# A change to a kernel

A Trainium2 kernel in raw Bass. Each change is traced through the code before it is run; then its result is given, and at the end why.

## The inputs

From the reference program:

~~~python
kernel_name = 'mk_seq_preln_d1_jaxref_r8_d2c7a4'
_drawn_inputs = setup_inputs
def setup_inputs(seed: int=0):
    np.random.seed(seed)
    _w = jnp.asarray
    def _L0_attn_setup():
        import jax, jax.numpy as jnp
        import numpy as np
        key = jax.random.key(seed)
        kx, kt = jax.random.split(key)
        b, n, d = (4, 512, 128)
        x = jax.random.normal(kx, (b, n, d), dtype=jnp.float32)
        t = jax.random.normal(kt, (n, d), dtype=jnp.float32)
        return {'x': x, 't': t}
    _L0_attn_in = _L0_attn_setup()
    def _L0_ffn_setup():
        import jax, jax.numpy as jnp
        import numpy as np
        D = 128
        N_EXP = 8
        TOP_K = 1
        key = jax.random.key(seed)
        ks = jax.random.split(key, 7)
        s = 0.02
        return {'x': jax.random.normal(ks[0], (4, 256, D), jnp.float32), 'gate_w': jax.random.normal(ks[1], (D, N_EXP), jnp.float32) * s, 'gate_b': jnp.zeros((N_EXP,), jnp.float32), 'w1': jax.random.normal(ks[2], (N_EXP, D, 4 * D), jnp.float32) * s, 'b1': jnp.zeros((N_EXP, 4 * D), jnp.float32), 'w2': jax.random.normal(ks[3], (N_EXP, 4 * D, D), jnp.float32) * s, 'b2': jnp.zeros((N_EXP, D), jnp.float32)}
    _L0_ffn_in = _L0_ffn_setup()
    _d = {'L0_attn_x': _L0_attn_in['x'], 'L0_attn_t': _L0_attn_in['t'], 'L0_ffn_gate_w': _L0_ffn_in['gate_w'], 'L0_ffn_gate_b': _L0_ffn_in['gate_b'], 'L0_ffn_w1': _L0_ffn_in['w1'], 'L0_ffn_b1': _L0_ffn_in['b1'], 'L0_ffn_w2': _L0_ffn_in['w2'], 'L0_ffn_b2': _L0_ffn_in['b2']}
    _x0 = _d['L0_attn_x']
    _d['L0_attn_x'] = jax.random.normal(jax.random.fold_in(jax.random.key(seed), 1), (4, 512, 128), dtype=_x0.dtype)
    del _x0
    return _d
def setup_inputs(seed=0):
    import zlib
    import numpy as np
    out = dict(_drawn_inputs(seed))
    spreads = {'L0_ffn_gate_b': (0.0, 0.8), 'L0_ffn_b1': (0.0, 0.8), 'L0_ffn_b2': (0.0, 2.0)}
    factors = {'L0_ffn_gate_w': 8.0, 'L0_ffn_w1': 8.0, 'L0_ffn_w2': 8.0}
    for name, (base, spread) in spreads.items():
        noise = np.random.default_rng([zlib.crc32(name.encode()), seed]).standard_normal(out[name].shape)
        drawn = base * np.exp(spread * noise) if base else spread * noise
        out[name] = jnp.asarray(drawn.astype(out[name].dtype))
    for name, factor in factors.items():
        out[name] = (out[name] * factor).astype(out[name].dtype)
    return out
~~~

## The kernel

This version passes the check below. Parts that the changes do not touch are left out, as marked.

~~~python
from contextlib import ExitStack
import concourse.bass as bass
from concourse import mybir
P = 128
ALU = mybir.AluOpType
ACT = mybir.ActivationFunctionType
F32 = mybir.dt.float32
I32 = mybir.dt.int32
U32 = mybir.dt.uint32
AX_X = mybir.AxisListType.X
B, N, D = 4, 512, 128
BLK = 2
S = N // BLK // P
KT = N // 2 // P
G = BLK * B * S
NE = 8
FF = 512
C = FF // P
TILES = G + NE - 1
EPS = 1e-5
ROW = D + 4
RSTD, NMR, WGT, TOK = D, D + 1, D + 2, D + 3
REGION = B * N + P
BLANK = NE * REGION
HG = G // BLK
CH = BLK * S
NOB = 4
def full_tiles(chunks):
    return -(-(chunks * B * P - NE * (P - 1)) // P)
PHASES = ((3, full_tiles(3)), (CH, TILES - full_tiles(3)))
WARM = 9
ON_ACT = (2, 3, 4, 4)
ON_ACT2 = 2
CORE = G + NE // 2
M_ID, M_RANK, M_ALT, M_PICK, M_CARRY = 0, P, 2 * P, 2 * P + 2, 2 * P + 2 + NE * B
M_IOTA = M_CARRY + NE * (B + 1)
M_REG = M_IOTA + 1
M_SEED = M_REG + NE
M_FIRST = M_SEED + NE
M_COLS = M_FIRST + NE
def build(nc, x, taps, gate_w, gate_b, w1, b1, w2, b2, fwd, inv, misc, tok, out):
    with ExitStack() as ctx:
        def sb(name, shape, dt=F32):
            return ctx.enter_context(nc.sbuf_tensor(name, shape, dt))
        def sem(name):
            return ctx.enter_context(nc.semaphore(name))
# ... lines 47 to 50 left out
        inv_sb = sb("inv_sb", [P, KT, 2, S, P])
        misc_sb = sb("misc_sb", [P, M_COLS])
        ones_sb = sb("ones_sb", [P, P])
        tok_sb = sb("tok_sb", [P, G], I32)
        gw_sb = sb("gw_sb", [P, NE])
        gb_sb = sb("gb_sb", [P, NE])
        w1_sb = sb("w1_sb", [P, NE, FF])
        w2_sb = sb("w2_sb", [P, NE, C, D])
        b1_sb = sb("b1_sb", [P, NE, C])
        b2_sb = sb("b2_sb", [P, NE, D])
        st = sb("st", [P, G, 6])
        mv = sb("mv", [P, G, 2])
        var = sb("var", [P, G])
        half = sb("half", [P, G])
        rstd = sb("rstd", [P, G])
# ... lines 66 to 79 left out
        NP = len(PHASES)
# ... lines 81 to 87 left out
        slot = sb("slot", [P, G], U32)
        cmp = sb("cmp", [P, NP, 4, NE])
        ecnt = sb("ecnt", [P, NP, 2])
        eidx = sb("eidx", [P, NP], I32)
        usedi = sb("usedi", [P, 1], I32)
        tfirst = sb("tfirst", [P, NP], I32)
        blank = sb("blank", [P, ROW])
        xs = sb("xs", [P, TILES, ROW])
        xsn = sb("xsn", [P, 4, D])
        xsT = sb("xsT", [P, 4, P])
        wst = sb("wst", [P, 4, C, P])
        hT = sb("hT", [P, 2, C, P])
        yb = sb("yb", [P, 2, D])
        ob = sb("ob", [P, NOB, D])
        ib = sb("ib", [P, NOB, 1], U32)
        warm = sb("warm", [P, 2])
        ps = ctx.enter_context(nc.psum_tensor("ps", [P, 8, 512], F32))
        scratch = nc.dram_tensor("scratch", [BLANK + P, ROW], F32)
        x_in = [[sem(f"x_in{k}{h}") for h in range(2)] for k in range(BLK)]
        t_in, inv_in, misc_in, tok_in = (sem(n) for n in ("t_in", "inv_in", "misc_in", "tok_in"))
        fwd_in = [sem(f"fwd_in{kt}") for kt in range(KT)]
        gate_in, w1_in, w2_in, b1_in, b2_in = (sem(n) for n in ("gate_in", "w1_in", "w2_in", "b1_in", "b2_in"))
        dve_step = sem("dve_step")
        ones_set = sem("ones_set")
        half_set = sem("half_set")
        blank_set = sem("blank_set")
        free_row, bn_done, seeded = sem("free_row"), sem("bn_done"), sem("seeded")
        var_done, rstd_done, nmr_done = sem("var_done"), sem("rstd_done"), sem("nmr_done")
        xn_act, xn_dve = sem("xn_act"), sem("xn_dve")
        t_spec, t_copied, k0_done, alt_done, k1_done = (sem(n) for n in ("t_spec", "t_copied", "k0_done", "alt_done", "k1_done"))
        x_spec, prods, y_conv = sem("x_spec"), sem("prods"), sem("y_conv")
        y_spec = [sem(f"y_spec{kt}") for kt in range(KT)]
        sums = sem("sums")
        tok_set = sem("tok_set")
        xt_psum, xt_done, logits = sem("xt_psum"), sem("xt_done"), sem("logits")
        df_done, ex_done, oh_done, cum_done, ranked = (sem(n) for n in ("df_done", "ex_done", "oh_done", "cum_done", "ranked"))
        free_done, blanks_out, tfirst_done = sem("free_done"), sem("blanks_out"), sem("tfirst_done")
        eidx_done, slot_done = sem("eidx_done"), sem("slot_done")
        rows_out = [sem(f"rows_out{i}") for i in range(NP)]
        xs_in = [sem(f"xs_in{n}") for n in range(TILES)]
        xsn_done, xsT_psum, xsT_done = sem("xsn_done"), sem("xsT_psum"), sem("xsT_done")
        wst_done, h_psum, h_done = sem("wst_done"), sem("h_psum"), sem("h_done")
        y_psum, yb_done, o_done = sem("y_psum"), sem("yb_done"), sem("o_done")
        o_out = [sem(f"o_out{n}") for n in range(NOB)]
        xng = xn.rearrange("p k s b d -> p (k s b) d")
        ident = misc_sb[:, M_ID:M_ID + P]
        rank_w = misc_sb[:, M_RANK:M_RANK + P]
        alt, nalt = misc_sb[:, M_ALT:M_ALT + 1], misc_sb[:, M_ALT + 1:M_ALT + 2]
# ... lines 136 to 144 left out
        def x_group(g):
            k, s, b = g // HG, g // B % S, g % B
            return x_sb[:, k, b, s, :]
        def load_groups(n):
            return [n // 2 * HG + s * B + n % 2 * 2 + b for s in range(S) for b in range(2)]
        def x_normalized(eng, n):
            eng.wait_ge(xn_act, sum(ON_ACT[:n]))
            eng.wait_ge(xn_dve, sum(4 - a for a in ON_ACT[:n]))
        def halves(a, k, h):
            return a.rearrange("p (k s h b) -> p k h s b", k=BLK, s=S, h=2)[:, k, h]
        def flat(a):
            return a.rearrange("p e g -> p (e g)")
        def by_group(a):
            return a.rearrange("p e g -> p g e")
        def all_e(a):
            return a.unsqueeze(1).to_broadcast([P, NE, B])
        def blank_tails(eng, experts):
            eng.wait_ge(free_done, 1)
            for e in experts:
                r = eng.value_load(freei[0:1, e:e + 1], min_val=0, max_val=BLANK - P)
                eng.dma_start(scratch[bass.ds(r, P), :], blank[:]).then_inc(blanks_out, 16)
        def phase_of(t):
            i = 0
            while t >= PHASES[i][1]:
                t -= PHASES[i][1]
                i += 1
            return i, t
        def load_tile(eng, t):
            i, n = phase_of(t)
            if n == 0:
                eng.wait_ge(tfirst_done, i + 1)
                eng.wait_ge(rows_out[i], 16 * B * (PHASES[i][0] - (PHASES[i - 1][0] if i else 0)))
                if i == NP - 1:
                    eng.wait_ge(blanks_out, 16 * (NE + 1))
            r = eng.value_load(tfirst[n:n + 1, i:i + 1], min_val=0, max_val=BLANK)
            eng.dma_start(xs[:, t, :], scratch[bass.ds(r, P), :]).then_inc(xs_in[t], 16)
        def all_tiles(eng, step, ahead, behind=0):
            for t in range(-ahead, CORE - ahead):
                if t == CORE - ahead - 1:
                    eng.wait_ge(eidx_done, NP)
                    used = eng.value_load(usedi[0:1, 0:1], min_val=0, max_val=PHASES[-1][1])
                step(t, CORE)
            with eng.If(used > CORE - TILES + PHASES[-1][1]):
                for t in range(CORE - ahead, TILES + behind):
                    step(t, TILES)
            with eng.Else():
                for t in range(CORE - ahead, CORE + behind):
                    step(t, CORE)
        def expert_of(eng, t):
            i, n = phase_of(t)
            if n == 0:
                eng.wait_ge(eidx_done, i + 1)
            return eng.value_load(eidx[n:n + 1, i:i + 1], min_val=0, max_val=NE - 1)
        block = ctx.enter_context(nc.Block())
        @block.sync
        def _(sp):
            xv = x.rearrange("b (k p s) d -> k p b (s d)", k=BLK, s=S)
            def load_x(k, h):
                sp.dma_start(x_sb[:, k, 2 * h:2 * h + 2].rearrange("p b s d -> p b (s d)"),
                             xv[k, :, 2 * h:2 * h + 2, :]).then_inc(x_in[k][h], 16)
            load_x(0, 0)
            for kt in range(KT):
                n = S * 2 * P
                sp.dma_start(fwd_sb[:, kt].rearrange("p b c d -> p (b c d)"), fwd[:, kt * n:(kt + 1) * n]
                             ).then_inc(fwd_in[kt], 16)
            load_x(0, 1)
            load_x(1, 0)
            load_x(1, 1)
            sp.dma_start(inv_sb.rearrange("p a b c d -> p (a b c d)"), inv).then_inc(inv_in, 16)
            sp.dma_start(tok_sb[:], tok).then_inc(tok_in, 16)
            sp.dma_start(gw_sb[:], gate_w).then_inc(gate_in, 16)
            sp.dma_start(gb_sb[0:1, :], gate_b.partition_broadcast(1)).then_inc(gate_in, 16)
            sp.dma_start(b1_sb[:], b1.rearrange("e (p c) -> p e c", c=C)).then_inc(b1_in, 16)
            sp.dma_start(b2_sb.rearrange("p e d -> p (e d)"),
                          b2.rearrange("e d -> (e d)").partition_broadcast(P)).then_inc(b2_in, 16)
            sp.dma_start(w1_sb[:], w1.rearrange("e d f -> d e f")).then_inc(w1_in, 16)
            sp.dma_start(w2_sb.rearrange("p e c d -> p e (c d)"),
                         w2.rearrange("e (p c) d -> p e (c d)", c=C)).then_inc(w2_in, 16)
            sp.wait_ge(blank_set, 2)
            sp.dma_start(scratch[BLANK:BLANK + P, :], blank[:]).then_inc(blanks_out, 16)
            blank_tails(sp, range(2))
            def step(t, end):
                load_tile(sp, t)
            all_tiles(sp, step, 0)
        @block.scalar
        def _(act):
            act.dma_start(t_sb.rearrange("p k s d -> p k (s d)"),
                          taps.rearrange("(k p s) d -> p k (s d)", k=BLK, s=S)).then_inc(t_in, 16)
            act.dma_start(misc_sb[:], misc).then_inc(misc_in, 16)
            act.wait_ge(half_set, 1)
            nc.scalar.activation(warm[:, 1:2], half[:, 0:1], ACT.Identity)
            def normalize(src, g, scale, bias):
                nc.scalar.activation(xng[:, g, :], src, ACT.Identity, bias=bias, scale=scale).then_inc(xn_act, 1)
            for n in range(2 * BLK):
                act.wait_ge(nmr_done, n + 1)
                for g in load_groups(n)[:ON_ACT[n]]:
                    normalize(x_group(g), g, rstd[:, g:g + 1], nmr[:, g:g + 1])
                if n == 0:
                    for kt in range(KT):
                        act.wait_ge(t_spec, kt + 1)
                        nc.scalar.activation(ts[:, kt].rearrange("p k r d -> p (k r d)"), ps[:, 6 + kt, :],
                                             ACT.Copy).then_inc(t_copied, 1)
                if n == 1:
                    for kt in range(KT):
                        act.wait_ge(t_copied, kt + 1)
                        nc.scalar.activation(k0i[:, kt, 0, :], ts[:, kt, 0, 1, :], ACT.Copy, scale=-1.0).then_inc(k0_done, 1)
                        nc.scalar.activation(k0i[:, kt, 1, :], ts[:, kt, 0, 1, :], ACT.Copy).then_inc(k0_done, 1)
                    act.wait_ge(misc_in, 16)
                    for kt in range(KT):
                        nc.scalar.activation(t_alt[:, kt, 0:2, :], ts[:, kt, 0], ACT.Copy, scale=alt).then_inc(alt_done, 1)
                        nc.scalar.activation(t_alt[:, kt, 2, :], ts[:, kt, 0, 0, :], ACT.Copy, scale=nalt).then_inc(alt_done, 1)
            def gate_exp(c):
                act.wait_ge(df_done, c + 1)
                nc.scalar.activation(flat(ex[:, c]), flat(df[:, c]), ACT.Exp).then_inc(ex_done, 1)
            act.wait_ge(x_spec, 3 * BLK * KT)
            for c in range(CH):
                act.wait_ge(nmr_done, 2 * BLK + c + 1)
                for g in range(B * c, B * c + ON_ACT2):
                    normalize(rows[:, g, 0:D], g, rows[:, g, RSTD:RSTD + 1], rows[:, g, NMR:NMR + 1])
                if c >= 1:
                    gate_exp(c - 1)
                act.wait_ge(xt_psum, c + 1)
                nc.scalar.activation(xT[:, B * c:B * c + B, :].rearrange("p g d -> p (g d)"),
                                     ps[:, CH + c % 2, :], ACT.Copy).then_inc(xt_done, 1)
            gate_exp(CH - 1)
            nc.scalar.activation(warm[:, 0:1], half[:, 0:1], ACT.Gelu)
            act.wait_ge(blank_set, 2)
            blank_tails(act, range(2, NE))
            act.wait_ge(b1_in, 16)
            def step(t, end):
                par = t % 2
                e = expert_of(act, t)
                act.wait_ge(h_psum, t + 1)
                if t >= 2:
                    act.wait_ge(y_psum, t - 1)
                for c in range(C):
                    nc.scalar.activation(hT[:, par, c, :], ps[:, 2 + par, c * P:(c + 1) * P], ACT.Gelu,
                                         bias=b1_sb[:, bass.ds(e, 1), c]).then_inc(h_done, 1)
            all_tiles(act, step, 0)
        @block.gpsimd
        def _(pool):
            nc.gpsimd.memset(ones_sb[:], 1.0).then_inc(ones_set, 1)
            nc.gpsimd.memset(half[:], -0.5).then_inc(half_set, 1)
            nc.gpsimd.memset(blank[:, 0:TOK], 0.0).then_inc(blank_set, 1)
            nc.gpsimd.memset(blank.bitcast(I32)[:, TOK:TOK + 1], B * N).then_inc(blank_set, 1)
            pool.wait_ge(half_set, 1)
            def inv_sqrt(n, r, v, w, mr):
                pool.wait_ge(var_done, n + 1)
                nc.gpsimd.tensor_tensor(r, v, w, ALU.pow).then_inc(rstd_done, 1)
                pool.wait_ge(rstd_done, n + 1)
                nc.gpsimd.tensor_tensor(mr, mr, r, ALU.mult).then_inc(nmr_done, 1)
            for n in range(2 * BLK):
                inv_sqrt(n, *(halves(a, n // 2, n % 2) for a in (rstd, var, half, nmr)))
            for kt in range(KT):
                pool.wait_ge(alt_done, 2 * kt + 2)
                nc.gpsimd.tensor_tensor(k1r[:, kt, :], ts[:, kt, 1, 0, :], t_alt[:, kt, 1, :], ALU.subtract).then_inc(k1_done, 1)
                nc.gpsimd.tensor_tensor(k1i[:, kt, 0, :], t_alt[:, kt, 2, :], ts[:, kt, 1, 1, :], ALU.subtract).then_inc(k1_done, 1)
                nc.gpsimd.tensor_tensor(k1i[:, kt, 1, :], t_alt[:, kt, 0, :], ts[:, kt, 1, 1, :], ALU.add).then_inc(k1_done, 1)
            pool.wait_ge(tok_in, 16)
            nc.gpsimd.tensor_copy(rows.bitcast(I32)[:, :, TOK], tok_sb[:]).then_inc(tok_set, 1)
            for n, (kt, term) in enumerate(((0, 0), (1, 0), (0, 1), (1, 1))):
                pool.wait_ge(prods, n + 1)
                nc.gpsimd.tensor_tensor(ya[:, kt, term], pr[:, kt, term, 0], pr[:, kt, term, 1], ALU.add
                                        ).then_inc(sums if term else y_spec[kt], 1)
            pool.wait_ge(prods, 5)
            nc.gpsimd.tensor_tensor(pr[:, 0, 2, 0], pr[:, 0, 2, 0], pr[:, 0, 2, 1], ALU.add).then_inc(sums, 1)
            pool.wait_ge(sums, 3)
            nc.gpsimd.tensor_tensor(ya[:, 0, 1], ya[:, 0, 1], pr[:, 0, 2, 0], ALU.add).then_inc(y_spec[0], 1)
            def scatter(g):
                phase = sum(g // B >= c for c, _ in PHASES)
                nc.gpsimd.indirect_dma_start(
                    out=scratch.ap(), out_offset=bass.IndirectOffsetOnAxis(ap=slot[:, g:g + 1], axis=0),
                    in_=rows[:, g, :], in_offset=None).then_inc(rows_out[phase], 16)
            def inv_sqrt_x1(c):
                g0, g1 = B * c, B * c + B
                inv_sqrt(2 * BLK + c, rows[:, g0:g1, RSTD], var[:, g0:g1], half[:, g0:g1], rows[:, g0:g1, NMR])
            inv_sqrt_x1(0)
            inv_sqrt_x1(1)
            inv_sqrt_x1(2)
            pool.wait_ge(tok_set, 1)
            for g in range(G):
                if g % B == 0:
                    pool.wait_ge(slot_done, g // B + 1)
                if g == B // 2:
                    inv_sqrt_x1(3)
                scatter(g)
            def result(t, end):
                pool.wait_ge(o_done, t + 1)
                nc.gpsimd.indirect_dma_start(
                    out=out, out_offset=bass.IndirectOffsetOnAxis(ap=ib[:, t % NOB, :], axis=0),
                    in_=ob[:, t % NOB, :], in_offset=None, bounds_check=B * N - 1, oob_is_err=False
                ).then_inc(o_out[t % NOB], 16)
                if t == end - 1:
                    for n in range(NOB):
                        pool.wait_ge(o_out[n], 16 * len(range(n, end, NOB)))
            all_tiles(pool, result, 0)
        @block.vector
        def _(dve):
            done = [0]
            def link(ins):
                done[0] += 1
                ins.then_inc(dve_step, 1)
                dve.wait_ge(dve_step, done[0])
            def bn(groups, src):
                for g in groups:
                    last = nc.vector.bn_stats(st[:, g, :], src(g))
                return last
            def aggregate(groups, part, mr):
                for g in groups:
                    last = nc.vector.bn_aggr(mv[:, g, :], st[:, g, :])
                link(last)
                nc.vector.tensor_scalar(mr, part(mv[:, :, 0]), -1.0, None, ALU.mult)
                nc.vector.tensor_scalar(part(var), part(mv[:, :, 1]), EPS, None, ALU.add).then_inc(var_done, 1)
            def normalize(g, src, r):
                nc.vector.tensor_scalar(xng[:, g, :], src, mv[:, g, 0:1], r, ALU.subtract, ALU.mult).then_inc(xn_dve, 1)
            def stats_x(n):
                def part(a):
                    return halves(a, n // 2, n % 2)
                dve.wait_ge(x_in[n // 2][n % 2], 16)
                link(bn(load_groups(n), x_group))
                aggregate(load_groups(n), part, part(nmr))
            def normalize_x(n):
                dve.wait_ge(rstd_done, n + 1)
                for g in load_groups(n)[ON_ACT[n]:]:
                    normalize(g, x_group(g), rstd[:, g:g + 1])
# ... lines 370 to 374 left out
            stats_x(3)
            def times(kt, term, b0=0, b1=B):
                if term == 2:
                    spec = ps[:, 4 + 2 * kt:6 + 2 * kt, :]
                else:
                    spec = ps[:, b0 + kt, :].rearrange("p (r n) -> p r n", r=2)
                spec = spec.rearrange("p r (b d) -> p r b d", d=D)
                re = k1r[:, kt] if term == 1 else ts[:, kt, 0, 0, :]
                im = k1i[:, kt] if term == 1 else k0i[:, kt]
                to = pr[:, kt, term, :, :, b0 * D:b1 * D].rearrange("p n r (b d) -> p n r b d", d=D)
                nc.vector.tensor_tensor(to[:, 0], spec, re.unsqueeze(1).unsqueeze(1).to_broadcast([P, 2, b1 - b0, D]), ALU.mult)
                return nc.vector.tensor_tensor(to[:, 1], spec[:, ::-1], im.unsqueeze(2).to_broadcast([P, 2, b1 - b0, D]),
                                               ALU.mult)
            for h in range(2):
                for kt in range(KT):
# ... lines 390 to 392 left out
                    if h:
                        last.then_inc(prods, 1)
                    if h and kt == 0:
                        dve.wait_ge(k1_done, 3)
# ... lines 397 to 405 left out
            def last_spectrum():
                dve.wait_ge(prods, 6)
                link(nc.vector.tensor_tensor(pr[:, 1, 2, 0], pr[:, 1, 2, 0], pr[:, 1, 2, 1], ALU.add))
                dve.wait_ge(sums, 2)
                nc.vector.tensor_tensor(ya[:, 1, 1], ya[:, 1, 1], pr[:, 1, 2, 0], ALU.add).then_inc(y_spec[1], 1)
            def make_x1(c):
                k, s = c // S, c % S
                dve.wait_ge(y_conv, c + 1)
                link(nc.vector.tensor_tensor(rows[:, B * c:B * c + B, 0:D], x_sb[:, k, :, s, :],
                                             ps[:, c, :].rearrange("p (b d) -> p b d", d=D), ALU.add))
                bn(range(B * c, B * c + B), lambda g: rows[:, g, 0:D]).then_inc(bn_done, 1)
            def stats_x1(c):
                g0 = B * c
                dve.wait_ge(bn_done, c + 1)
                aggregate(range(g0, g0 + B), lambda a: a[:, g0:g0 + B], rows[:, g0:g0 + B, NMR])
            def normalize_x1(c):
                dve.wait_ge(rstd_done, 2 * BLK + c + 1)
                for g in range(B * c + ON_ACT2, B * c + B):
                    normalize(g, rows[:, g, 0:D], rows[:, g, RSTD:RSTD + 1])
# ... lines 425 to 438 left out
            def weigh(c):
                dve.wait_ge(ex_done, c + 1)
                link(nc.vector.tensor_reduce(red[:, c, 2], by_group(ex[:, c]), AX_X, ALU.add))
                nc.vector.reciprocal(rows[:, B * c:B * c + B, WGT], red[:, c, 2])
            def place(c):
                dve.wait_ge(ranked, c + 1)
                link(nc.vector.tensor_tensor(pos[:, c], rank_ps[c].rearrange("p (e g) -> p e g", g=B), oh[:, c, :, 1:], ALU.mult))
                link(nc.vector.tensor_reduce(red[:, c, 3], by_group(pos[:, c]), AX_X, ALU.add))
                nc.vector.tensor_copy(slot[:, B * c:B * c + B], red[:, c, 3]).then_inc(slot_done, 1)
            def count(i):
                dve.wait_ge(free_row, i + 1)
                link(nc.vector.tensor_copy(free[:, i], free_ps[i]))
                if i == NP - 1:
                    nc.vector.tensor_copy(freei[0:1, :], free[0:1, i]).then_inc(free_done, 1)
            def plan(i):
                b, br = (base[:, i], base_row[:, i]) if i else (region, tile_row)
                last, n = i == NP - 1, PHASES[i][1]
                end, start, m, taken = (ends[:, i, j] for j in range(4))
                link(nc.vector.tensor_tensor(cnt[:, i], free[:, i], b, ALU.subtract))
                link(nc.vector.tensor_scalar(cnti[:, i, 0], cnt[:, i], float(P - 1 if last else 0), None, ALU.add))
                link(nc.vector.tensor_scalar(cnti[:, i, 1], cnti[:, i, 0], 7, None, ALU.logical_shift_right))
                link(nc.vector.tensor_tensor_scan(end, ones_sb[:, 0:NE], cnti[:, i, 1], 0.0, ALU.mult, ALU.add))
                nc.vector.tensor_scalar(cmp[:, i, 0], end, iota, None, ALU.is_le)
                link(nc.vector.tensor_tensor(start, end, cnti[:, i, 1], ALU.subtract))
                nc.vector.tensor_reduce(ecnt[:, i, 0:1], cmp[:, i, 0], AX_X, ALU.add)
                nc.vector.scalar_tensor_tensor(cmp[:, i, 1], start, iota, cmp[:, i, 0], ALU.is_le, ALU.subtract)
                link(nc.vector.scalar_tensor_tensor(cmp[:, i, 2], start, float(-P), br, ALU.mult, ALU.add))
                if last:
                    nc.vector.tensor_copy(usedi[0:1, :], end[0:1, NE - 1:NE])
                nc.vector.tensor_scalar(eidx[:, i:i + 1], ecnt[:, i, 0:1], float(NE - 1), None, ALU.min).then_inc(eidx_done, 1)
                link(nc.vector.tensor_tensor(cmp[:, i, 3], cmp[:, i, 2], cmp[:, i, 1], ALU.mult))
                link(nc.vector.tensor_reduce(ecnt[:, i, 1:2], cmp[:, i, 3], AX_X, ALU.add))
                nc.vector.tensor_scalar(tfirst[:, i:i + 1], ecnt[:, i, 1:2], float(BLANK), None, ALU.add).then_inc(tfirst_done, 1)
                if not last:
                    link(nc.vector.tensor_scalar(m, start, float(n), None, ALU.min))
                    link(nc.vector.scalar_tensor_tensor(taken, end, float(n), m, ALU.min, ALU.subtract))
                    nc.vector.scalar_tensor_tensor(base[:, i + 1], taken, float(P), b, ALU.mult, ALU.add)
                    link(nc.vector.scalar_tensor_tensor(base_row[:, i + 1], taken, float(P), br, ALU.mult, ALU.add))
# ... lines 477 to 499 left out
            plan(0)
            choose(3)
            weigh(3)
            place(3)
            count(1)
            plan(1)
            dve.wait_ge(w1_in, 16)
            dve.wait_ge(b2_in, 16)
            expert = {}
            def finish(t):
                par = t % NOB
                e = expert[t]
                w = xs[:, t, WGT:WGT + 1]
                nc.vector.scalar_tensor_tensor(yb[:, par % 2, :].unsqueeze(1), b2_sb[:, bass.ds(e, 1), :], w,
                                               xs[:, t, 0:D].unsqueeze(1), ALU.mult, ALU.add).then_inc(yb_done, 1)
                if t >= NOB:
                    dve.wait_ge(o_out[par], 16 * (t // NOB))
                nc.vector.tensor_copy(ib[:, par, :], xs.bitcast(U32)[:, t, TOK:TOK + 1])
                dve.wait_ge(yb_done, t + 1)
                dve.wait_ge(y_psum, t + 1)
                nc.vector.scalar_tensor_tensor(ob[:, par, :], ps[:, 4 + par % 2, 0:D], w, yb[:, par % 2, :],
                                               ALU.mult, ALU.add).then_inc(o_done, 1)
            def hold_w1(u):
                e = expert[u] = expert_of(dve, u)
                if u >= 4:
                    dve.wait_ge(h_psum, u - 3)
                nc.vector.tensor_copy(wst[:, u % 4], w1_sb[:, bass.ds(e, 1), :].rearrange("p e (q c) -> p (e c) q", c=C)
                                      ).then_inc(wst_done, 1)
            def normalize_rows(u):
                dve.wait_ge(xs_in[u], 16)
                if u >= 4:
                    dve.wait_ge(xsT_psum, u - 3)
                nc.vector.tensor_scalar(xsn[:, u % 4, :], xs[:, u, 0:D], xs[:, u, RSTD:RSTD + 1], xs[:, u, NMR:NMR + 1],
                                        ALU.mult, ALU.add).then_inc(xsn_done, 1)
            def transposed(u):
                dve.wait_ge(xsT_psum, u + 1)
                if u >= 4:
                    dve.wait_ge(h_psum, u - 3)
                nc.vector.tensor_copy(xsT[:, u % 4, :], ps[:, u % 2, 0:P]).then_inc(xsT_done, 1)
            def step(t, end):
                if t == -3:
                    for u in range(3):
                        hold_w1(u)
                if 0 <= t < end - 3:
                    hold_w1(t + 3)
                if t == -2:
                    transposed(0)
                    normalize_rows(1)
                else:
                    if t + 3 < end:
                        normalize_rows(t + 3)
                    if 0 <= t + 2 < end:
                        transposed(t + 2)
                if t >= 1:
                    finish(t - 1)
            all_tiles(dve, step, 3, 1)
        @block.tensor
        def _(pe):
            def transform(dst, kt, ri, rhs):
                for s in range(S):
                    last = nc.tensor.matmul(dst, fwd_sb[:, kt, s, ri, :], rhs[s], start=(s == 0), stop=(s == S - 1))
                return last
            pe.wait_ge(ones_set, 1)
            for _ in range(WARM):
                nc.tensor.matmul(ps[:, 0, 0:P], ones_sb[:], ones_sb[:], start=True, stop=True)
            pe.wait_ge(t_in, 16)
            for kt in range(KT):
                pe.wait_ge(fwd_in[kt], 16)
                for k in range(BLK):
                    for ri in range(2):
                        q = (2 * k + ri) * D
                        last = transform(ps[:, 6 + kt, q:q + D], kt, ri, [t_sb[:, k, s, :] for s in range(S)])
                last.then_inc(t_spec, 1)
            for k, b0, b1 in ((0, 0, 2), (0, 2, 4), (1, 0, 4)):
                x_normalized(pe, 2 * k + b1 // 2)
                for kt in range(KT):
                    for ri in range(2):
# ... lines 577 to 580 left out
                        if k and kt:
                            pe.wait_ge(t_copied, ri + 1)
                        transform(to, kt, ri, [xn[:, k, s, b0:b1, :] for s in range(S)]
                                  ).then_inc(x_spec, 1)
            def inverse(c, kt):
                k, s = c // S, c % S
                pe.wait_ge(y_spec[kt], k + 1)
                for ri in range(2):
                    last = nc.tensor.matmul(ps[:, c, :], inv_sb[:, kt, ri, s, :], ya[:, kt, k, ri, :],
                                            start=(kt == 0 and ri == 0), stop=(kt == KT - 1 and ri == 1))
                if kt == KT - 1:
                    last.then_inc(y_conv, 1)
            def transposes(c):
                pe.wait_ge(xn_act, sum(ON_ACT) + ON_ACT2 * (c + 1))
                pe.wait_ge(xn_dve, G - sum(ON_ACT) + (B - ON_ACT2) * (c + 1))
                if c >= 2:
                    pe.wait_ge(xt_done, c - 1)
                for b in range(B):
                    last = nc.tensor.transpose(ps[:, CH + c % 2, b * P:(b + 1) * P], xng[:, B * c + b, :], ident)
                last.then_inc(xt_psum, 1)
            def gate_logits(c):
                lg_v = lg_ps[c].rearrange("p (e g) -> p g e", g=B)
                nc.tensor.matmul(lg_v, ones_sb[0:1, :], gb_sb[0:1, :].unsqueeze(1).to_broadcast([1, B, NE]),
                                 start=True, stop=False)
                pe.wait_ge(xt_done, c + 1)
                for b in range(B):
                    last = nc.tensor.matmul(lg_v[:, b, :], xT[:, B * c + b, :], gw_sb[:], start=False, stop=(b == B - 1))
                last.then_inc(logits, 1)
            def keep_warm(n):
                for _ in range(n):
                    nc.tensor.matmul(ps[:, 7, 0:P], ones_sb[:], ones_sb[:], start=True, stop=True)
            def ranks(c):
                rank_v = rank_ps[c].rearrange("p (e g) -> p e g", g=B)
                pe.wait_ge(oh_done, c + 1)
                nc.tensor.matmul(rank_v, rank_w, oh[:, c, :, 1:], start=True, stop=False)
                pe.wait_ge(cum_done, c + 1)
                nc.tensor.matmul(rank_v, ones_sb[:], cum[:, c, :, 1:], start=False, stop=True).then_inc(ranked, 1)
                for i, (chunks, _) in enumerate(PHASES):
                    if chunks == c + 1:
                        nc.tensor.matmul(free_ps[i], ones_sb[:], cum[:, c, :, B], start=True, stop=True).then_inc(free_row, 1)
            pe.wait_ge(inv_in, 16)
            pe.wait_ge(prods, 4)
            for c in range(3):
                for kt in range(KT):
                    inverse(c, kt)
            pe.wait_ge(misc_in, 16)
            pe.wait_ge(gate_in, 32)
            pe.wait_ge(prods, 6)
            transposes(0)
            inverse(3, 0)
            gate_logits(0)
            inverse(3, 1)
            transposes(1)
            ranks(0)
            gate_logits(1)
            transposes(2)
            keep_warm(9)
            ranks(1)
            gate_logits(2)
            transposes(3)
            keep_warm(6)
            ranks(2)
            gate_logits(3)
            keep_warm(14)
            ranks(3)
            pe.wait_ge(w2_in, 16)
            pe.wait_ge(free_done, 1)
            keep_warm(22)
            def transpose_rows(u):
                pe.wait_ge(xsn_done, u + 1)
                if u >= 2:
                    pe.wait_ge(xsT_done, u - 1)
                nc.tensor.transpose(ps[:, u % 2, 0:P], xsn[:, u % 4, :], ident).then_inc(xsT_psum, 1)
            def hidden(u):
                pe.wait_ge(xsT_done, u + 1)
                pe.wait_ge(wst_done, u + 1)
                if u >= 2:
                    pe.wait_ge(h_done, C * (u - 1))
                for c in range(C):
                    last = nc.tensor.matmul(ps[:, 2 + u % 2, c * P:(c + 1) * P], wst[:, u % 4, c, :], xsT[:, u % 4, :],
                                            start=True, stop=True)
                last.then_inc(h_psum, 1)
            def project(t):
                e = expert_of(pe, t)
                if t >= 2:
                    pe.wait_ge(o_done, t - 1)
                for c in range(C):
                    pe.wait_ge(h_done, C * t + c + 1)
                    last = nc.tensor.matmul(ps[:, 4 + t % 2, 0:D], hT[:, t % 2, c, :], w2_sb[:, bass.ds(e, 1), c, :],
                                            start=(c == 0), stop=(c == C - 1))
                last.then_inc(y_psum, 1)
            def step(t, end):
                if t == -1:
                    hidden(0)
                    transpose_rows(1)
                else:
                    if t + 2 < end:
                        transpose_rows(t + 2)
                    if 0 <= t + 1 < end:
                        hidden(t + 1)
                if t >= 0:
                    project(t)
            all_tiles(pe, step, 2)
_INS = ['L0_attn_x', 'L0_attn_t', 'L0_ffn_gate_w', 'L0_ffn_gate_b', 'L0_ffn_w1', 'L0_ffn_b1', 'L0_ffn_w2', 'L0_ffn_b2']
def _constants(np):
    L = 2 * N // BLK
    k = np.arange(L // 2)
    n = np.arange(N // BLK)
    th = 2 * np.pi * np.outer(n, k + 0.5) / L
    f = np.stack([np.cos(th), -np.sin(th)], 1)
    fwd = f.reshape(P, S, 2, KT, P).transpose(0, 3, 1, 2, 4)
    inv = (f * (2.0 / L)).reshape(P, S, 2, KT, P).transpose(4, 3, 2, 1, 0)
    misc = np.zeros((P, M_COLS))
    misc[:, M_ID:M_ID + P] = np.eye(P)
    misc[:, M_RANK:M_RANK + P] = np.triu(np.ones((P, P)), 1) - 1
    misc[:, M_ALT] = 1 - 2 * (np.arange(P) % 2)
    misc[:, M_ALT + 1] = -misc[:, M_ALT]
    misc[:, M_PICK:M_CARRY] = np.repeat(np.arange(NE, 0, -1), B)
    misc[:, M_CARRY:M_IOTA] = np.tile(np.arange(B + 1) > 0, NE)
    misc[:, M_IOTA] = np.arange(P)
    misc[:, M_REG:M_SEED] = np.arange(NE) * REGION
    misc[:, M_SEED:M_FIRST] = np.arange(NE) * (REGION // P)
    misc[:, M_FIRST:] = np.arange(NE) * REGION - BLANK + P * np.arange(P)[:, None]
    kk, ss, bb = np.meshgrid(np.arange(BLK), np.arange(S), np.arange(B), indexing="ij")
    tok = (bb * N + kk * (N // BLK) + ss).reshape(1, G) + S * np.arange(P)[:, None]
    return (fwd.reshape(P, -1).astype(np.float32), inv.reshape(P, -1).astype(np.float32),
            misc.astype(np.float32), tok.astype(np.int32))
def kernel(**inputs):
# ... lines 709 to 716 left out
    for name, a in named:
        arrays[f"in_{name}_dram"] = a
        args.append(nc.dram_tensor(f"in_{name}_dram", a.shape, _mybir.dt.from_np(a.dtype), kind="ExternalInput").ap())
    out = nc.dram_tensor("out_0_dram", (B * N, D), _mybir.dt.float32, kind="ExternalOutput").ap()
# ... lines 721 to 724 left out
~~~

## The check

Each version is built for the chip and then run in the instruction-level simulator with its race detector on. The run must end, and the outputs must be finite and agree with the reference within bounds. A version can fail by a data race, a semaphore race, a deadlock, NaN or inf, wrong values, a read of memory that it has not written, or a refusal by the build. The simulator fills memory that was never written with NaN and refuses most reads of bytes that still belong to an earlier tile.

## Change 1, to the kernel above

~~~diff
--- before.py
+++ after.py
@@ -24,7 +24,8 @@
 BLANK = NE * REGION
 HG = G // BLK
 CH = BLK * S
-NOB = 4
+NOB = 8
+NW = 6
 def full_tiles(chunks):
     return -(-(chunks * B * P - NE * (P - 1)) // P)
 PHASES = ((3, full_tiles(3)), (CH, TILES - full_tiles(3)))
@@ -54,8 +55,8 @@
         tok_sb = sb("tok_sb", [P, G], I32)
         gw_sb = sb("gw_sb", [P, NE])
         gb_sb = sb("gb_sb", [P, NE])
-        w1_sb = sb("w1_sb", [P, NE, FF])
         w2_sb = sb("w2_sb", [P, NE, C, D])
+        b1_rows = sb("b1_rows", [NE * C, P])
         b1_sb = sb("b1_sb", [P, NE, C])
         b2_sb = sb("b2_sb", [P, NE, D])
         st = sb("st", [P, G, 6])
@@ -95,18 +96,18 @@
         xs = sb("xs", [P, TILES, ROW])
         xsn = sb("xsn", [P, 4, D])
         xsT = sb("xsT", [P, 4, P])
-        wst = sb("wst", [P, 4, C, P])
+        wst = sb("wst", [P, NW, C, P])
         hT = sb("hT", [P, 2, C, P])
-        yb = sb("yb", [P, 2, D])
+        yb = sb("yb", [P, NOB, D])
         ob = sb("ob", [P, NOB, D])
-        ib = sb("ib", [P, NOB, 1], U32)
         warm = sb("warm", [P, 2])
         ps = ctx.enter_context(nc.psum_tensor("ps", [P, 8, 512], F32))
         scratch = nc.dram_tensor("scratch", [BLANK + P, ROW], F32)
         x_in = [[sem(f"x_in{k}{h}") for h in range(2)] for k in range(BLK)]
         t_in, inv_in, misc_in, tok_in = (sem(n) for n in ("t_in", "inv_in", "misc_in", "tok_in"))
         fwd_in = [sem(f"fwd_in{kt}") for kt in range(KT)]
-        gate_in, w1_in, w2_in, b1_in, b2_in = (sem(n) for n in ("gate_in", "w1_in", "w2_in", "b1_in", "b2_in"))
+        gate_in, w2_in, b1_in, b2_in = (sem(n) for n in ("gate_in", "w2_in", "b1_in", "b2_in"))
+        b1_psum, b1_done = sem("b1_psum"), sem("b1_done")
         dve_step = sem("dve_step")
         ones_set = sem("ones_set")
         half_set = sem("half_set")
@@ -126,7 +127,8 @@
         rows_out = [sem(f"rows_out{i}") for i in range(NP)]
         xs_in = [sem(f"xs_in{n}") for n in range(TILES)]
         xsn_done, xsT_psum, xsT_done = sem("xsn_done"), sem("xsT_psum"), sem("xsT_done")
-        wst_done, h_psum, h_done = sem("wst_done"), sem("h_psum"), sem("h_done")
+        wst_in = [sem(f"wst_in{n}") for n in range(NW)]
+        h_psum, h_done = sem("h_psum"), sem("h_done")
         y_psum, yb_done, o_done = sem("y_psum"), sem("yb_done"), sem("o_done")
         o_out = [sem(f"o_out{n}") for n in range(NOB)]
         xng = xn.rearrange("p k s b d -> p (k s b) d")
@@ -178,18 +180,11 @@
                     eng.wait_ge(blanks_out, 16 * (NE + 1))
             r = eng.value_load(tfirst[n:n + 1, i:i + 1], min_val=0, max_val=BLANK)
             eng.dma_start(xs[:, t, :], scratch[bass.ds(r, P), :]).then_inc(xs_in[t], 16)
-        def all_tiles(eng, step, ahead, behind=0):
-            for t in range(-ahead, CORE - ahead):
-                if t == CORE - ahead - 1:
-                    eng.wait_ge(eidx_done, NP)
-                    used = eng.value_load(usedi[0:1, 0:1], min_val=0, max_val=PHASES[-1][1])
-                step(t, CORE)
+        def all_tiles(eng, tiles):
+            tiles(0, CORE)
+            used = eng.value_load(usedi[0:1, 0:1], min_val=0, max_val=PHASES[-1][1])
             with eng.If(used > CORE - TILES + PHASES[-1][1]):
-                for t in range(CORE - ahead, TILES + behind):
-                    step(t, TILES)
-            with eng.Else():
-                for t in range(CORE - ahead, CORE + behind):
-                    step(t, CORE)
+                tiles(CORE, TILES)
         def expert_of(eng, t):
             i, n = phase_of(t)
             if n == 0:
@@ -214,18 +209,23 @@
             sp.dma_start(tok_sb[:], tok).then_inc(tok_in, 16)
             sp.dma_start(gw_sb[:], gate_w).then_inc(gate_in, 16)
             sp.dma_start(gb_sb[0:1, :], gate_b.partition_broadcast(1)).then_inc(gate_in, 16)
-            sp.dma_start(b1_sb[:], b1.rearrange("e (p c) -> p e c", c=C)).then_inc(b1_in, 16)
+            sp.dma_start(b1_rows[:], b1.rearrange("e (c p) -> (e c) p", c=C)).then_inc(b1_in, 16)
             sp.dma_start(b2_sb.rearrange("p e d -> p (e d)"),
                           b2.rearrange("e d -> (e d)").partition_broadcast(P)).then_inc(b2_in, 16)
-            sp.dma_start(w1_sb[:], w1.rearrange("e d f -> d e f")).then_inc(w1_in, 16)
-            sp.dma_start(w2_sb.rearrange("p e c d -> p e (c d)"),
-                         w2.rearrange("e (p c) d -> p e (c d)", c=C)).then_inc(w2_in, 16)
+            sp.dma_start(w2_sb.rearrange("p e c d -> p (e c) d"),
+                         w2.rearrange("e (c p) d -> p (e c) d", c=C)).then_inc(w2_in, 16)
             sp.wait_ge(blank_set, 2)
             sp.dma_start(scratch[BLANK:BLANK + P, :], blank[:]).then_inc(blanks_out, 16)
             blank_tails(sp, range(2))
-            def step(t, end):
-                load_tile(sp, t)
-            all_tiles(sp, step, 0)
+            def tiles(first, end):
+                for u in range(first, end):
+                    load_tile(sp, u)
+                    e = expert_of(sp, u)
+                    if u >= NW:
+                        sp.wait_ge(h_psum, u - NW + 1)
+                    sp.dma_start(wst[:, u % NW].rearrange("p c q -> p (c q)"),
+                                 w1[bass.ds(e, 1)].rearrange("e d f -> d (e f)")).then_inc(wst_in[u % NW], 16)
+            all_tiles(sp, tiles)
         @block.scalar
         def _(act):
             act.dma_start(t_sb.rearrange("p k s d -> p k (s d)"),
@@ -257,6 +257,8 @@
                 act.wait_ge(df_done, c + 1)
                 nc.scalar.activation(flat(ex[:, c]), flat(df[:, c]), ACT.Exp).then_inc(ex_done, 1)
             act.wait_ge(x_spec, 3 * BLK * KT)
+            act.wait_ge(b1_psum, 1)
+            nc.scalar.activation(b1_sb.rearrange("p e c -> p (e c)"), ps[:, 7, 0:NE * C], ACT.Copy).then_inc(b1_done, 1)
             for c in range(CH):
                 act.wait_ge(nmr_done, 2 * BLK + c + 1)
                 for g in range(B * c, B * c + ON_ACT2):
@@ -270,17 +272,18 @@
             nc.scalar.activation(warm[:, 0:1], half[:, 0:1], ACT.Gelu)
             act.wait_ge(blank_set, 2)
             blank_tails(act, range(2, NE))
-            act.wait_ge(b1_in, 16)
-            def step(t, end):
-                par = t % 2
-                e = expert_of(act, t)
-                act.wait_ge(h_psum, t + 1)
-                if t >= 2:
-                    act.wait_ge(y_psum, t - 1)
-                for c in range(C):
-                    nc.scalar.activation(hT[:, par, c, :], ps[:, 2 + par, c * P:(c + 1) * P], ACT.Gelu,
-                                         bias=b1_sb[:, bass.ds(e, 1), c]).then_inc(h_done, 1)
-            all_tiles(act, step, 0)
+            act.wait_ge(b1_done, 1)
+            def tiles(first, end):
+                for t in range(first, end):
+                    par = t % 2
+                    e = expert_of(act, t)
+                    act.wait_ge(h_psum, t + 1)
+                    if t >= 2:
+                        act.wait_ge(y_psum, t - 1)
+                    for c in range(C):
+                        nc.scalar.activation(hT[:, par, c, :], ps[:, 2 + par, c * P:(c + 1) * P], ACT.Gelu,
+                                             bias=b1_sb[:, bass.ds(e, 1), c]).then_inc(h_done, 1)
+            all_tiles(act, tiles)
         @block.gpsimd
         def _(pool):
             nc.gpsimd.memset(ones_sb[:], 1.0).then_inc(ones_set, 1)
@@ -328,16 +331,16 @@
                 if g == B // 2:
                     inv_sqrt_x1(3)
                 scatter(g)
-            def result(t, end):
-                pool.wait_ge(o_done, t + 1)
-                nc.gpsimd.indirect_dma_start(
-                    out=out, out_offset=bass.IndirectOffsetOnAxis(ap=ib[:, t % NOB, :], axis=0),
-                    in_=ob[:, t % NOB, :], in_offset=None, bounds_check=B * N - 1, oob_is_err=False
-                ).then_inc(o_out[t % NOB], 16)
-                if t == end - 1:
-                    for n in range(NOB):
-                        pool.wait_ge(o_out[n], 16 * len(range(n, end, NOB)))
-            all_tiles(pool, result, 0)
+            def tiles(first, end):
+                for t in range(first, end):
+                    pool.wait_ge(o_done, t + 1)
+                    nc.gpsimd.indirect_dma_start(
+                        out=out, out_offset=bass.IndirectOffsetOnAxis(ap=xs.bitcast(U32)[:, t, TOK:TOK + 1], axis=0),
+                        in_=ob[:, t % NOB, :], in_offset=None, bounds_check=B * N - 1, oob_is_err=False
+                    ).then_inc(o_out[t % NOB], 16)
+                for n in range(NOB):
+                    pool.wait_ge(o_out[n], 16 * len(range(n, end, NOB)))
+            all_tiles(pool, tiles)
         @block.vector
         def _(dve):
             done = [0]
@@ -503,28 +506,19 @@
             place(3)
             count(1)
             plan(1)
-            dve.wait_ge(w1_in, 16)
             dve.wait_ge(b2_in, 16)
-            expert = {}
             def finish(t):
                 par = t % NOB
-                e = expert[t]
+                e = expert_of(dve, t)
                 w = xs[:, t, WGT:WGT + 1]
-                nc.vector.scalar_tensor_tensor(yb[:, par % 2, :].unsqueeze(1), b2_sb[:, bass.ds(e, 1), :], w,
+                nc.vector.scalar_tensor_tensor(yb[:, par, :].unsqueeze(1), b2_sb[:, bass.ds(e, 1), :], w,
                                                xs[:, t, 0:D].unsqueeze(1), ALU.mult, ALU.add).then_inc(yb_done, 1)
                 if t >= NOB:
                     dve.wait_ge(o_out[par], 16 * (t // NOB))
-                nc.vector.tensor_copy(ib[:, par, :], xs.bitcast(U32)[:, t, TOK:TOK + 1])
                 dve.wait_ge(yb_done, t + 1)
                 dve.wait_ge(y_psum, t + 1)
-                nc.vector.scalar_tensor_tensor(ob[:, par, :], ps[:, 4 + par % 2, 0:D], w, yb[:, par % 2, :],
+                nc.vector.scalar_tensor_tensor(ob[:, par, :], ps[:, 4 + par % 2, 0:D], w, yb[:, par, :],
                                                ALU.mult, ALU.add).then_inc(o_done, 1)
-            def hold_w1(u):
-                e = expert[u] = expert_of(dve, u)
-                if u >= 4:
-                    dve.wait_ge(h_psum, u - 3)
-                nc.vector.tensor_copy(wst[:, u % 4], w1_sb[:, bass.ds(e, 1), :].rearrange("p e (q c) -> p (e c) q", c=C)
-                                      ).then_inc(wst_done, 1)
             def normalize_rows(u):
                 dve.wait_ge(xs_in[u], 16)
                 if u >= 4:
@@ -536,23 +530,19 @@
                 if u >= 4:
                     dve.wait_ge(h_psum, u - 3)
                 nc.vector.tensor_copy(xsT[:, u % 4, :], ps[:, u % 2, 0:P]).then_inc(xsT_done, 1)
-            def step(t, end):
-                if t == -3:
-                    for u in range(3):
-                        hold_w1(u)
-                if 0 <= t < end - 3:
-                    hold_w1(t + 3)
-                if t == -2:
-                    transposed(0)
-                    normalize_rows(1)
-                else:
-                    if t + 3 < end:
-                        normalize_rows(t + 3)
-                    if 0 <= t + 2 < end:
-                        transposed(t + 2)
-                if t >= 1:
-                    finish(t - 1)
-            all_tiles(dve, step, 3, 1)
+            def tiles(first, end):
+                for t in range(first - 3, end + 1):
+                    if t == first - 2:
+                        transposed(first)
+                        normalize_rows(first + 1)
+                    else:
+                        if t + 3 < end:
+                            normalize_rows(t + 3)
+                        if first <= t + 2 < end:
+                            transposed(t + 2)
+                    if t >= first + 1:
+                        finish(t - 1)
+            all_tiles(dve, tiles)
         @block.tensor
         def _(pe):
             def transform(dst, kt, ri, rhs):
@@ -626,6 +616,8 @@
             pe.wait_ge(misc_in, 16)
             pe.wait_ge(gate_in, 32)
             pe.wait_ge(prods, 6)
+            pe.wait_ge(b1_in, 16)
+            nc.tensor.transpose(ps[:, 7, 0:NE * C], b1_rows[:], ident[0:NE * C, 0:NE * C]).then_inc(b1_psum, 1)
             transposes(0)
             inverse(3, 0)
             gate_logits(0)
@@ -634,6 +626,7 @@
             ranks(0)
             gate_logits(1)
             transposes(2)
+            pe.wait_ge(b1_done, 1)
             keep_warm(9)
             ranks(1)
             gate_logits(2)
@@ -653,7 +646,7 @@
                 nc.tensor.transpose(ps[:, u % 2, 0:P], xsn[:, u % 4, :], ident).then_inc(xsT_psum, 1)
             def hidden(u):
                 pe.wait_ge(xsT_done, u + 1)
-                pe.wait_ge(wst_done, u + 1)
+                pe.wait_ge(wst_in[u % NW], 16 * (u // NW + 1))
                 if u >= 2:
                     pe.wait_ge(h_done, C * (u - 1))
                 for c in range(C):
@@ -669,18 +662,19 @@
                     last = nc.tensor.matmul(ps[:, 4 + t % 2, 0:D], hT[:, t % 2, c, :], w2_sb[:, bass.ds(e, 1), c, :],
                                             start=(c == 0), stop=(c == C - 1))
                 last.then_inc(y_psum, 1)
-            def step(t, end):
-                if t == -1:
-                    hidden(0)
-                    transpose_rows(1)
-                else:
-                    if t + 2 < end:
-                        transpose_rows(t + 2)
-                    if 0 <= t + 1 < end:
-                        hidden(t + 1)
-                if t >= 0:
-                    project(t)
-            all_tiles(pe, step, 2)
+            def tiles(first, end):
+                for t in range(first - 2, end):
+                    if t == first - 1:
+                        hidden(first)
+                        transpose_rows(first + 1)
+                    else:
+                        if t + 2 < end:
+                            transpose_rows(t + 2)
+                        if first <= t + 1 < end:
+                            hidden(t + 1)
+                    if t >= first:
+                        project(t)
+            all_tiles(pe, tiles)
 _INS = ['L0_attn_x', 'L0_attn_t', 'L0_ffn_gate_w', 'L0_ffn_gate_b', 'L0_ffn_w1', 'L0_ffn_b1', 'L0_ffn_w2', 'L0_ffn_b2']
 def _constants(np):
     L = 2 * N // BLK
~~~

### Trace

1. The diff in order.
   - NOB goes from 4 to 8, and NW=6 is new.
   - `w1_sb` goes, `b1_rows` [32,128] arrives, `wst` has 6 slots, `yb` and `ob` have 8, `ib` goes.
   - Semaphores `w1_in` and `wst_done` go; `b1_psum`, `b1_done` and `wst_in[6]` arrive.
   - `all_tiles` becomes tiles(0,20) plus a conditional tiles(20,23), without its own eidx wait.
   - SP: b1 and w2 use (c p) order, and w1 is fetched per tile into `wst`.
   - ACT copies bank 7 columns 0:32 to `b1_sb`.
   - Pool takes output offsets from `xs`, and its final waits move after the loop.
   - DVE: `hold_w1` goes, and `finish` loads its own expert.
   - PE: a transpose of `b1_rows` into bank 7, a `b1_done` wait before `keep_warm(9)`, a `wst_in` wait in `hidden`, a new loop.

2. Constants: S=2, KT=2, G=16, C=4, TILES=23. full_tiles(3)=ceil(520/128)=5, so PHASES=((3,5),(4,18)) and CORE=20. The condition is used > 15, and 20 tiles hold 5+15, so the branch still covers exactly the excess. SBUF per partition loses 16 KiB (`w1_sb`) and gains 4 (`wst`), 3 (`yb`), 2 (`ob`) and 0.5 (`b1_rows`) KiB, a net fall. Ten more semaphores appear; the list, with 23 `xs_in`, stays well below the 256 that the Trainium skill's overview page gives.

3. Do weight layouts agree? `wst[d, c, q]` now holds w1[e, d, c*128+q]. `hidden` gives partition q of column block c the hidden unit c*128+q. `b1_rows` row e*4+c, column p is b1[e, c*128+p]; its transpose puts that at [p, e*4+c], which is `b1_sb[p,e,c]`. `w2_sb[p,e,c,:]` is w2[e, c*128+p, :]. All three use f=c*128+p. In the DRAM views e has stride 4*128 (b1) or 4*16384 (w2), so (e c) merges evenly. In `w1[bass.ds(e, 1)]`, e has size 1, so (e f) is one run of 512 per partition. The layouts match.

4. The b1 transpose: in [32,128], identity [32,32], out [128,32], fp32 in PSUM. `misc_in` and `b1_in` are waited on first. Does bank 7 still hold something live? Bank 7 carried the t spectrum and, through `ps[:, 4+2*kt:6+2*kt]`, the last x spectrum for kt=1. PE has waited `prods` 6, so DVE has read it, and ACT's `ts` copies precede, since the k=1, kt=1 spectra waited on `t_copied`. Nothing live is lost.

5. Can PE write bank 7 while ACT copies it? After the transpose come `transposes(0)` (bank 4), `inverse(3,·)` (bank 3), `transposes(1)` (bank 5), and logits and ranks, whose banks are defined in left-out lines. The PSUM page makes any two-engine overlap in bank × quadrant a collision. In the base, `keep_warm(9)` writes bank 7 right after `gate_logits(1)` and `ranks(0)` with no wait for DVE to read their results; a version that passes cannot keep those results in bank 7. The next bank 7 writer is then `keep_warm(9)`, now behind `pe.wait_ge(b1_done, 1)`.

6. Does the new ACT wait close a cycle? ACT waits on `b1_psum` after `x_spec` 12. PE reaches the transpose after `inv_in`, `prods` 4, `y_spec` and `prods` 6. The products need `ts`, k0 (ACT, earlier) and k1 (Pool, fed by the earlier `alt_done`). None needs ACT's c=0 normalization. PE's `b1_done` wait comes after `transposes(2)`, whose `xt_done` 1 follows the b1 copy on ACT. No cycle. ACT's tile loop waits on `b1_done` before its bias reads.

7. SP loop. u=0: `tfirst_done` 1, `rows_out[0]` 192, load xs[0]; `eidx_done` 1; w1 into slot 0. u=5: phase index 1, n=0, so `tfirst_done` 2 and `eidx_done` 2, slot 5. u=6: `h_psum` ≥ 1, slot 0 again. `hidden(0)` puts its increment on its last matmul; the TensorE page states that matmuls complete in program order, so slot 0 is free. u=19: `h_psum` ≥ 14, so `hidden(13)` is done, and 13%6=1=19%6.
   - PE: u=0 waits on `wst_in[0]` 16, u=6 on 32, u=19 on `wst_in[1]` 64 (19//6=3), matching loads 1, 7, 13, 19. A later load on the same semaphore needs the earlier `hidden`, so DMA partial counts from two loads cannot mix.

8. Can SP's wait starve the tile rows? xs[u+1] is issued after `h_psum` ≥ u-5, meaning `hidden(u-6)`. PE does that at step u-7, needing `transpose_rows(u-5)` and earlier projects up to u-8. All those rows were issued. The queue advances. The phase 1 rows at u=5 need scatters and ACT blanks, all before their tile loops and independent of the tiles.

9. DVE loop, range(-3,21): t=-3 normalizes 0; t=-2 does transposed 0, normalize 1; t=-1 normalizes 2, transposed 1; t=0 normalizes 3, transposed 2; t=1 adds finish 0; t=20 is finish 19. Second call, range(17,24): normalize 20; transposed 20 and normalize 21; normalize 22 and transposed 21; transposed 22; finish 20, 21, 22. Each tile appears once.
   - PE, range(-2,20): rows 0; hidden 0, rows 1; rows 2, hidden 1, project 0; t=19 project 19. Second, range(18,23): rows 20; hidden 20, rows 21; rows 22, hidden 21, project 20; hidden 22, project 21; project 22.
   - Cumulative counts continue: `xsn_done` 21, `h_done` 84 and `o_done` 19 are met by the first 20 tiles. DVE at t requires rows t+2, which PE issues before project t, and that project requires only finish t-2. No cyclic wait.

10. `hold_w1` took away a `h_psum` wait and the DVE reads of w1. The `xsT` slot keeps its own `h_psum` u-3 wait and `xsn` keeps `xsT_psum` u-3. First writes to banks 0 and 2 remain behind DVE work through `xsn_done` and `xsT_done`; bank 4 is behind ACT through `h_done`.

11. `usedi` is now read with no direct `eidx_done` wait. SP, ACT, PE and DVE all call `expert_of` at t=5, which waits for 2. Pool calls none: is it ordered? It has waited for `o_done` 20. DVE issues finish only after plan(1), whose `usedi` copy precedes linked steps waited on `dve_step`. The order is carried through.

12. Output. `ob` slot t%8: at t=8 DVE waits on `o_out[0]` 16; at t=19, `o_out[3]` 32, from tiles 3 and 11. Pool's final counts for end=20 are 3 for n<4 and 2 otherwise, for 23 they are 3 for n<7 and 2 for n=7. `yb` has an 8-deep ring with `yb_done` before the read; (t%8)%2 is t%2, agreeing with PE's bank 4+t%2. Offsets `xs[:, t, TOK:TOK+1]` are uint32 [P,1], written by the load whose `xs_in[t]` DVE awaited before `xsn`, then ordered to Pool by `o_done` t+1. xs[t] has a slot of its own and is never rewritten. Blank rows carry 2048, over the 2047 bound, and are skipped.

13. Weighed: no printed access is left unordered and all counts match. The riskiest new access is ACT's read of bank 7 beside PE's writes, closed by `pe.wait_ge(b1_done, 1)` before `keep_warm(9)`; the next is the reuse of `wst` slots, closed by `sp.wait_ge(h_psum, u - NW + 1)`. Residual doubt lies in the left-out bank assignments and in how the builder takes the dynamic w1 view. The forecast is a pass.

Verdict before the run: it passes the check (chance of passing: 88 in 100).

### Result

The version failed with a data race.

~~~text
RaceCondition: Single-core race (core 0)
READ(wst) without proper synchronization with prior op WRITE(wst) that updates wst_in0 to 32, but this READ only waited on wst_in0 >= 16. The prior op is SDMA packets on HWDGE queue of SP (qSPDynamicHW) engines 0,1,2,3,4,5,6,7,8,9,10,11,12,13,14,15 (#29 on engine 0).
Prior Instruction I-299 :  SP DMACopy out=[dt.float32@wst_set:[[3072, 128], [1, 512]], R64[SP_bcreg0_lo:SP_bcreg0_hi]] in=[dt.float32@in_L0_ffn_w1_dram_set:R[SP_tmp_297][[512, 128], [1, 512]], R64[SP_bcreg0_lo:SP_bcreg0_hi]] queue=qSPDynamicHW mode=Copy oob_is_err=True cce_op=AluOpType.bypass single_packet=False ant_dge_precooked=True  update:S[wst_in0]+=16
Current Instruction I-3385 :  PE Matmult wait:S[h_done]>=12 out=[dt.float32@ps_set+1024:[[4096, 128], [1, 128]]] in=[dt.float32@xsT_set:[[512, 128], [1, 128]], dt.float32@wst_set:[[3072, 128], [1, 128]]] start_tensor_calc=True stop_tensor_calc=True tile_size=(128, 128) tile_position=(0, 0) 
~~~

## Trying a fix

The message sets a PE read of `wst` against an SP load that raises `wst_in0` to 32, which is tile 6 into slot 0. The read's `h_done>=12` is `C * (u - 1)` for u=4; its output at `ps`+1024 is bank 2. Its `wst` address has no offset, so it reads slot 0, whereas tile 4 lies in slot 4. The change gives SP and `wst_in` the index `u % NW`, but leaves `wst[:, u % 4, c, :]` in `hidden`. PE therefore waits on `wst_in[4]` and reads slot 0, which SP may refill once `h_psum` is 1; the last `wst_in[0]` wait was for 16. The reader must take slot `u % NW`. The `u % 4` on `xsT` and `xsn` fits their four slots and stays.

~~~diff
--- before.py
+++ after.py
@@ -651,5 +651,5 @@
                     pe.wait_ge(h_done, C * (u - 1))
                 for c in range(C):
-                    last = nc.tensor.matmul(ps[:, 2 + u % 2, c * P:(c + 1) * P], wst[:, u % 4, c, :], xsT[:, u % 4, :],
+                    last = nc.tensor.matmul(ps[:, 2 + u % 2, c * P:(c + 1) * P], wst[:, u % NW, c, :], xsT[:, u % 4, :],
                                             start=True, stop=True)
                 last.then_inc(h_psum, 1)
~~~

With `u % NW` in `hidden`, load, wait and read name one slot. Tile 4 reads slot 4 after `wst_in[4]` reaches 16, and tile 6 reads slot 0 after `wst_in[0]` reaches 32. SP's `h_psum` wait then guards the slot's true last reader. No count or space changes. What remains is a second fault that the early stop hid, in the later tiles, the output ring or the conditional branch; their printed counts agree, so a pass is likely. Chance of passing: 90 in 100.

The patched version passed the check.

The pass confirms that the line that read `wst[:, u % 4, c, :]` was at fault, and the check met no second fault behind it; the patched version was not run on a chip. The patch cures the fault: each tile now reads the slot that its load filled. It adds no wait and gives up no part of the change. The printed code shows no other subscript of `wst` left on the old depth.

## Why change 1 failed

The rule that the message applies is that a read and a write of the same bytes must be ordered, one way or the other; here nothing orders tile 4's read of slot 0 against the load of tile 6. Before the change `hold_w1` wrote `wst[:, u % 4]` after a wait on `h_psum`, and PE waited on `wst_done`. A chip is harmed too, by the code alone: tile 4 would multiply by tile 0's or tile 6's expert weights, or a mix, wrong whenever those experts differ from its own.

The trace in hindsight. Step 7 went wrong. Its "so slot 0 is free" is false of the failing version, where tile 4 reads slot 0 after `hidden(0)`. The counts "matching loads 1, 7, 13, 19" are right, but the step followed only the semaphore index and SP's write index. It never quoted the matmul. The diff prints `for c in range(C):` as the last context line after the changed wait in `hidden`, and the full kernel prints the read just below. Evaluating that line at u = 4 was enough.

Step 10 treated the removal of `hold_w1` as settled for `xsT` and `xsn` but did not revisit the reader of `wst`.

Step 5's "right after" is inexact: `transposes(2)` stands between `gate_logits(1)` and `keep_warm(9)`, with a wait on `xn_dve`. Whether that wait covers DVE's reads of the results depends on left-out lines, so the step's inference about bank 7 is not proved by the printed code. The slip played no part in the failure.

Step 13's "no printed access is left unordered" and its citing of `sp.wait_ge(h_psum, u - NW + 1)` as closing slot reuse are false of the failing version; in the patched version that wait does close it.

Step 9's sentence that `xsn_done` 21 and `h_done` 84 "are met by the first 20 tiles" is also false: tiles 0 to 19 give 20 and 80, and the rest comes from tile 20 in the second call, where `normalize_rows(20)` and the four activations of tile 20 supply it. This slip is harmless; of the three counts only `o_done` 19 is met by the first call. The space and semaphore totals of step 2, the loop ranges of step 9 and the `o_out` counts of step 12 hold.

To carry over. When a ring's depth changes, list every subscript of that buffer, readers on untouched lines included, and evaluate each at the first index where the old and new moduli differ (here u = 4).
